# A change to a kernel

A Trainium2 kernel in raw Bass. Each change is traced through the code before it is run; then its result is given, and at the end why.

## The inputs

From the reference program:

~~~python
kernel_name = 'mk_xattn_ffn_d1_seqx_r4_10a197'
~~~

The reference program's inputs, by name, type and shape:

~~~text
x: float32 [16, 112, 256]
ctx_1024: float32 [16, 375, 256]
L0_xattn_w_sim: float32 [768]
L0_xattn_b_sim: float32 [1]
L0_xattn_W_qv: float32 [1024, 256]
L0_xattn_b_qv: float32 [256]
L0_ffn_ln1_w: float32 [4, 256]
L0_ffn_ln2_w: float32 [4, 256]
L0_ffn_wq: float32 [4, 256, 1024]
L0_ffn_wk: float32 [4, 256, 256]
L0_ffn_wv: float32 [4, 256, 256]
L0_ffn_wo: float32 [4, 1024, 256]
L0_ffn_wr: float32 [4, 256, 8]
L0_ffn_wg: float32 [4, 8, 256, 512]
L0_ffn_wu: float32 [4, 8, 256, 512]
L0_ffn_wd: float32 [4, 8, 512, 256]
~~~

## The kernel

This version passes the check below. Parts that the changes do not touch are left out, as marked.

~~~python
from contextlib import ExitStack
import concourse.bass as bass
from concourse import mybir
ALU = mybir.AluOpType
ACT = mybir.ActivationFunctionType
AX_X = mybir.AxisListType.X
F32 = mybir.dt.float32
BF16 = mybir.dt.bfloat16
U32 = mybir.dt.uint32
I32 = mybir.dt.int32
B, S, D = 16, 112, 256
CTX = 375
CR = 125
CB = CTX // CR
L, NH, NKV, HD = 4, 16, 4, 64
FF, E, TOPK = 512, 8, 2
KD = D // 128
GB = 4
GN = GB * S
# ... lines 20 to 24 left out
SLOT = 128
DECS = 5
PARTS = ((0, 9), (9, 16))
PN = max(z - a for a, z in PARTS)
WHOLE = -(-(PARTS[0][1] * S * TOPK - E * (SLOT - 1)) // SLOT)
NT = B * S * TOPK // SLOT + E - 1
TILES = ((NT + 1) // 2, NT // 2)
FIRST = PARTS[0][1] * S * TOPK // SLOT + E
NK = NT - E
MA = PARTS[0][1] * S // SLOT
MB = ((B - PARTS[0][1]) * S + SLOT - 1) // SLOT
HROWS = NT * SLOT
assert NT % 2 == 1 and WHOLE % 2 == 0
DX = D + 4
# ... lines 39 to 42 left out
C_ID, C_H = 0, 128
# ... lines 44 to 59 left out
def constants():
# ... lines 61 to 74 left out
    c[:, C_M:C_M + MA] = SLOT * (1 + np.arange(MA))
    c[:, C_T:C_T + NK] = np.arange(NK)
    c[:, C_G:C_G + E] = SLOT * (WHOLE + np.arange(E))
    c[:, C_TRI:C_END] = (np.arange(E)[None, :] <= np.arange(E)[:, None]).reshape(-1)
    for j in range(2):
        for part, n in ((0, 64), (1, S - 64)):
            row = 64 * part + np.arange(n)[:, None]
            c[64 * j:64 * j + n, C_ROWS + part * S:C_ROWS + part * S + S] = t[None, :] == row
            c[64 * j:64 * j + n, C_CAUSAL + part * S:C_CAUSAL + part * S + S] = np.where(t[None, :] < row, np.float32(NEG), np.float32(0))
    c[:, C_H:C_H + PN] = -0.5
    return c
class Steps:
    def __init__(self, engine, sem, base):
        self.engine, self.sem, self.base, self.n = engine, sem, base, 0
    def __call__(self, instruction):
        self.n += 1
        instruction.then_inc(self.sem, 1)
        self.engine.wait_ge(self.sem, self.base + self.n)
def xattn_ffn(nc, x, ctx_1024, w_sim, b_sim, W_qv, b_qv, ln1_w, ln2_w, wq, wk, wv, wo, wr, wg, wu, wd, const, out):
    with ExitStack() as stack:
        def sb(name, shape, dt=F32):
            return stack.enter_context(nc.sbuf_tensor(name, shape, dt))
        def sem(name):
            return stack.enter_context(nc.semaphore(name))
# ... lines 99 to 105 stand in the diff
        wd_s = arena[:, 16384:24576]
        at = [0]
        def part(width, p=128):
            at[0] += width
            assert at[0] <= 24576
# ... lines 111 to 136 left out
        y_in = sb("y_in", [S, 2, TOPK, D])
# ... lines 138 to 145 left out
        xe = [sb(f"xe{u}", [128, DX])[:, :] for u in range(2)]
        res_l = qk[0:S, 0:B * D].rearrange("p (b d) -> p b d", b=B)
        v_s = sb("v_s", [S, GB, NKV * HD])
        parena = sb("parena", [128, NH * S])
        prob = parena[0:S, :].rearrange("q (n k) -> q n k", n=NH)
        tarena = sb("tarena", [128, NKV * GN])
        probT = tarena[0:S, :].rearrange("k (n t) -> k n t", n=NKV)
        y_late = [arena[0:S, i * TOPK * D:(i + 1) * TOPK * D].rearrange("p (k d) -> p k d", k=TOPK) for i in range(B - PARTS[0][1])]
# ... lines 154 to 160 stand in the diff
        hidT = hidG[0].rearrange("p (c t) -> p c t", c=4)
        rope = [sb(f"rope{i}", [128, GN]) for i in range(2)]
# ... lines 163 to 165 left out
        ident = cst[:, C_ID:C_ID + 128]
# ... lines 167 to 179 left out
        route = sb("route", [S, (4 * PN * TOPK + 1) * E + PN * TOPK])
# ... lines 181 to 183 left out
        hot_all, jump_all, mask_all = (route_part(PN * TOPK * E) for _ in range(3))
        rank_all = route_part((PN * TOPK + 1) * E)
        idxf_all = route_part(PN * TOPK)
        oh_b = [sb(f"oh_b{h}", [S, (z - a) * TOPK + 2, E], BF16) for h, (a, z) in enumerate(PARTS)]
# ... lines 188 to 190 left out
        whole, over, first, jump = (sb(n, [S, E]) for n in ("whole", "over", "first", "jump"))
        posf = sb("posf", [S, PN * TOPK])
        posn = sb("posn", [S, PN * TOPK], U32)
        pos = sb("pos", [S, B, TOPK], U32)
        pos_x = sb("pos_x", [S, B, TOPK], U32)
        wts = sb("wts", [S, B, TOPK])
        tef = sb("tef", [1, NK - WHOLE, 2 * E])
        tes = sb("tes", [1, NK - WHOLE])
        tew = sb("tew", [1, NK - WHOLE])
# ... lines 200 to 210 left out
        ps = stack.enter_context(nc.psum_tensor("ps", [128, 8, 512], F32))
        ld_const, ld_const2, ld_xw, ld_ln = sem("ld_const"), sem("ld_const2"), sem("ld_xw"), sem("ld_ln")
        ld_dec = [sem(f"ld_dec{i}") for i in range(DECS)]
        ld_x = [sem(f"ld_x{i}") for i in range(4)]
        ld_wq = sem("ld_wq")
        ld_wo, ld_wv, ld_mw, ld_raw, aw_ready = (sem(n) for n in ("ld_wo", "ld_wv", "ld_mw", "ld_raw", "aw_ready"))
        ld_xe = [sem(f"ld_xe{i}") for i in range(2)]
# ... lines 218 to 223 stand in the diff
        scattered = [sem(f"scattered{i}") for i in range(2)]
        c_bf, z_ready = sem("c_bf"), sem("z_ready")
        enc_ready, xT_done, decT_ready, encT_ready, e3_ready = (sem(n) for n in ("enc_ready", "xT_done", "decT_ready", "encT_ready", "e3_ready"))
        sim_done, max_ready, exp_done, rec_ready, attn_ready, aT_done, aT_ready, hq_done, hq_ready = (sem(n) for n in (
            "sim_done", "max_ready", "exp_done", "rec_ready", "attn_ready", "aT_done", "aT_ready", "hq_done", "hq_ready"))
        bt_top, bt_exp, bt_row, bt_col, hc_ready, wm_ready = (sem(n) for n in (
            "bt_top", "bt_exp", "bt_row", "bt_col", "hc_ready", "wm_ready"))
        eh_ready, xb_ready, p_done, r_ready, x_ready = (sem(n) for n in ("eh_ready", "xb_ready", "p_done", "r_ready", "x_ready"))
        p_v, p_qk, p_sc, p_pt, p_ot, p_wo, p_t2, p_lg, p_t1, p_rt = (sem(n) for n in (
            "p_v", "p_qk", "p_sc", "p_pt", "p_ot", "p_wo", "p_t2", "p_lg", "p_t1", "p_rt"))
        a_v, a_exp, a_pt, a_ot, a_sq1, a_xn1, a_t1, a_sq2, a_t2, a_rt = (sem(n) for n in (
            "a_v", "a_exp", "a_pt", "a_ot", "a_sq1", "a_xn1", "a_t1", "a_sq2", "a_t2", "a_rt"))
        d_rope, d_max, d_norm, d_wo, d_lg, d_x, d_yr, d_oh, d_rt, d_pos, d_te, d_out, d_gate = (sem(n) for n in (
            "d_rope", "d_max", "d_norm", "d_wo", "d_lg", "d_x", "d_yr", "d_oh", "d_rt", "d_pos", "d_te", "d_out", "d_gate"))
        m_tx, m_g, m_u, m_th, m_dn, moe_done = (sem(n) for n in ("m_tx", "m_g", "m_u", "m_th", "m_dn", "moe_done"))
        m_xT, m_tanh, m_hT = (sem(n) for n in ("m_xT", "m_tanh", "m_hT"))
        m_r, m_h, m_y, m_z = (sem(n) for n in ("m_r", "m_h", "m_y", "m_z"))
        dv, dm, dx, passed = sem("dv"), sem("dm"), sem("dx"), sem("passed")
        g_eps, g_r1, g_r2, g_rope = (sem(n) for n in ("g_eps", "g_r1", "g_r2", "g_rope"))
        var_ready, factors_ready = ([sem(f"{n}{i}") for i in ("e", "o")] for n in ("var", "factors"))
        ZP = 112
        zero = tarena[0:ZP, 0:5 * DX].rearrange("p (r d) -> p r d", r=5)
        rows = ZP * 5
        ZERO_STORES = HROWS // rows
        assert HROWS % rows == 0
# ... lines 249 to 251 left out
        def alone(engine):
            engine.sem_inc(passed, 1)
# ... lines 254 to 259 left out
        def _(sp):
# ... lines 261 to 286 left out
            def layer_of(a, l):
                return a[l] if isinstance(l, int) else a[bass.ds(l, 1)].rearrange("a r c -> (a r) c")
# ... lines 289 to 295 left out
                quarter = layer_of(wo, l).rearrange("(p j i d) n -> j d p i n", p=2, j=2, i=4)[j]
                sp.dma_start(wo_s[64 * j:64 * j + 64, 4 * p:4 * p + 4, :], quarter[:, p]).then_inc(ld_wo, 16)
# ... lines 298 to 308 stand in the diff
            load_dec(7)
            load_dec(8)
# ... lines 311 to 322 left out
            def layer_io(l, last):
# ... lines 324 to 329 left out
                def load_tile(T, u, peeled=False):
                    if not peeled:
                        sp.wait_ge(m_r, l * NT + T - 1)
                        alone(sp)
                    sp.dma_start(xe[u], sorted_x[bass.ds((NT - 1) * SLOT - T * SLOT, SLOT), :]).then_inc(ld_xe[u], 16)
                def store_tile(T, u):
# ... lines 336 to 356 stand in the diff
                    sp.dma_start(out[gs].rearrange("b s d -> s b d"), x_sb[:, gs, 0:D]).then_inc(st_out, 16)
                def between(piece):
# ... lines 359 to 365 left out
                sp.wait_ge(scattered[0], (l + 1) * 16 * PARTS[0][1] * TOPK)
                load_tile(0, 0, True)
                load_tile(1, 1, True)
# ... lines 369 to 396 stand in the diff
                        store_rows(0)
                if last:
# ... lines 399 to 404 left out
        def _(pool):
            pool.memset(tarena[:, :], 0.0).then_inc(z_ready, 1)
# ... lines 407 to 411 left out
            assert ZERO_FROM >= 0
            eps = Steps(pool, g_eps, 0)
            def norm_factors(out, var, at=0):
                width = var.shape[-1]
                alone(pool)
# ... lines 417 to 432 left out
            def arrange_weights(n):
                pool.wait_ge(ld_raw, n * 16 * 2)
                alone(pool)
                for k in range(KD):
                    for h in range(2):
                        for a in range(2):
                            for p in range(2):
                                src = raw[:, k, 0:NH * HD].rearrange("x (p j i h a d) -> x p h a i j d", p=2, j=2, i=4, h=2, a=2)[:, p, h, a]
                                dst = wqk_s[:, k, 2 + 4 * p:6 + 4 * p, :].rearrange("x i (j a h d) -> x h a i j d", j=2, a=2, h=2)[:, h, a]
                                pool.tensor_copy(dst, src)
                            src = raw[:, k, NH * HD:(NH + NKV) * HD].rearrange("x (p j h a d) -> x h a p j d", p=2, j=2, h=2, a=2)[:, h, a]
                            dst = wqk_s[:, k, 0:2, :].rearrange("x p (j a h d) -> x h a p j d", j=2, a=2, h=2)[:, h, a]
                            last = pool.tensor_copy(dst, src)
                last.then_inc(aw_ready, 1)
            def gather(l, b):
                if b >= 2:
                    pool.wait_ge(d_yr, l * B + b - 1)
                alone(pool)
                for k in range(TOPK):
                    pool.indirect_dma_start(
                        out=y_in[:, b % 2, k, :], out_offset=None,
                        in_=sorted_y[0:FIRST * SLOT, :] if b < PARTS[0][1] else sorted_y,
                        in_offset=bass.IndirectOffsetOnAxis(ap=pos[:, b, k:k + 1], axis=0)).then_inc(gathered[b % 2], 16)
# ... lines 456 to 459 left out
            def out_factors(l, h):
                a, z = PARTS[h]
# ... lines 462 to 467 left out
            def stored(l, tiles):
                for u in range(2):
                    pool.wait_ge(st_ye[u], (l - 1) * 16 * TILES[u] + (tiles + 1 - u) // 2 * 16 + 16)
            SOONER = (3, 7)
            def attention(l):
                for b in range(B):
# ... lines 474 to 476 left out
                    if l and b + LEAD + 1 < B:
                        if b + LEAD + 1 == PARTS[0][1]:
# ... lines 479 to 487 left out
                    if b == PARTS[0][1]:
                        out_factors(l, 0)
            def scatter(h, b):
                for k in range(TOPK):
                    pool.indirect_dma_start(
                        out=sorted_x if h == 0 else sorted_x[0:HROWS - WHOLE * SLOT, :],
                        out_offset=bass.IndirectOffsetOnAxis(ap=pos_x[:, b, k:k + 1], axis=0),
                        in_=x_sb[:, b, :], in_offset=None).then_inc(scattered[h], 16)
            def scatter_first(l, a, z):
                if a == 0:
                    pool.wait_ge(d_pos, l * 2 + 1)
                    alone(pool)
                for b in range(a, z):
                    scatter(0, b)
            def move_rows(l):
                scatter_first(l, SOONER[1], PARTS[0][1])
                out_factors(l, 1)
                pool.wait_ge(d_pos, l * 2 + 2)
# ... lines 506 to 511 stand in the diff
                    gather(l, b)
                in_factors(l, 0)
# ... lines 514 to 519 left out
            for i in range(-4, B + 4):
# ... lines 521 to 536 left out
                if ZERO_FROM <= i < B:
                    n = i - ZERO_FROM
                    pool.dma_start(sorted_x[rows * n:rows * n + rows, :].rearrange("(r p) d -> p r d", p=ZP), zero).then_inc(st_zero, 16)
# ... lines 540 to 549 left out
            for b in range(PARTS[0][1]):
                gather(L, b)
            stored(L, NT)
            for b in range(PARTS[0][1], B):
                i = b - PARTS[0][1]
                for k in range(TOPK):
                    pool.indirect_dma_start(
                        out=y_late[i][:, k, :], out_offset=None, in_=sorted_y,
                        in_offset=bass.IndirectOffsetOnAxis(ap=pos[:, b, k:k + 1], axis=0)).then_inc(late[i], 16)
        @block.tensor
        def _(pe):
            pe.wait_ge(ld_const, 16)
            def turn(b):
                pe.wait_ge(ld_dec[b % DECS], (b // DECS + 1) * 16)
                for k in range(KD):
                    for c in range(CB):
                        last = pe.transpose(ps[:, k, c * CR:c * CR + CR],
                                            dec[b % DECS][:, c, :].rearrange("p (m k) -> p k m", k=KD)[:, k], ident[0:CR, 0:CR])
                    last.then_inc(xT_done, 1)
                pe.wait_ge(enc_ready, b + 1)
                for k in range(KD):
                    last = pe.transpose(ps[:, 2, k * S:k * S + S],
                                        enc[:, b, :].rearrange("p (m k) -> p k m", k=KD)[:, k], ident[0:S, 0:S])
# ... lines 573 to 581 left out
            def batt_rows(m):
                pe.wait_ge(max_ready, 4 * m + 4)
                return pe.transpose(ps[0:2, 4, BT_ROW:BT_ROW + S], simmax[:, 2 * m:2 * m + 2], ident[0:S, 0:S])
            def batt_columns(m):
# ... lines 586 to 588 left out
                return pe.transpose(ps[0:S, 4, BT_COL:BT_COL + 2], batt_row, ident[0:2, 0:2])
# ... lines 590 to 612 left out
            def project(b, half):
# ... lines 614 to 621 left out
                pieces = [(hqT[:, b % 4, k, :], wqv[:, 2 + k, :]) for k in range(KD)]
# ... lines 623 to 628 left out
            def norm_turn(l, g, k, bank, at):
                if k == 0:
                    pe.wait_ge(a_xn1, l * B + 2 * g + 2)
                for u in range(2):
                    last = pe.transpose(ps[:, bank, at + u * S:at + u * S + S],
                                        xn1[:, u, :].rearrange("p (m k) -> p k m", k=KD)[:, k], ident[0:S, 0:S])
# ... lines 635 to 666 left out
            def layer(l, last_layer):
                def turn_probs(b, unit):
# ... lines 669 to 673 left out
                    for i in range(4):
                        last = pe.transpose(ps[0:S, 4 + j, i * S:i * S + S], prob[:, p * 8 + j * 4 + i, :], ident[0:S, 0:S])
# ... lines 676 to 687 left out
                def turn_x(b):
                    pe.wait_ge(d_wo, l * B + b + 1)
                    for k in range(KD):
                        last = pe.transpose(ps[:, 7, k * S:k * S + S],
                                            x_sb[:, b, 0:D].rearrange("p (m k) -> p k m", k=KD)[:, k], ident[0:S, 0:S])
# ... lines 693 to 706 left out
                def count_rows(h, bank):
                    pe.wait_ge(d_oh, l * 2 + h + 1)
                    N = (PARTS[h][1] - PARTS[h][0]) * TOPK
# ... lines 710 to 713 left out
                        pe.matmul(ps[0:S, bank, RANKS + n * E:RANKS + out_w], ones_b[:, :], hot[:, E:E + out_w - n * E],
                                  start=False, stop=False)
# ... lines 716 to 722 stand in the diff
                        last = pe.transpose(ps[:, bank, k * SLOT:k * SLOT + SLOT],
                                            xe[u][:, 0:D].rearrange("p (m k) -> p k m", k=KD)[:, k], ident)
                    last.then_inc(m_tx, 1)
                def up(T, u, e, w, bank, done):
                    for k in range(KD):
# ... lines 728 to 750 stand in the diff
                    return pe.value_load(tile_e[0:1, bass.ds(T, 1)], min_val=0, max_val=E - 1)
                def early_turns(T):
                    n = l + 1
                    if T == AHEAD + 3:
# ... lines 755 to 757 left out
                    if T == AHEAD + 7:
                        norm_turn(n, 1, 0, 5, 256)
                    if T == AHEAD + 8:
                        pe.wait_ge(a_t1, n * B + 3)
                        norm_turn(n, 1, 1, 5, 256)
                def early_heads(T):
                    n, m = l + 1, T - AHEAD - 3
# ... lines 765 to 771 left out
                def iteration(b):
                    g, odd = b // 2, b % 2
                    more = g + 1 < NP
                    if b:
# ... lines 776 to 793 left out
                        if b == B - 1:
                            pe.wait_ge(ld_mw, (l + 1) * 16 * 3 * E)
                            pe.wait_ge(d_te, l * 2 + 1)
                            e0, e1 = expert_of(0), expert_of(1)
# ... lines 798 to 803 left out
                    else:
# ... lines 805 to 807 left out
                        elif more:
                            heads_of(l, g + 1, 2, 0)
                        else:
                            up(0, 0, e0, wg_s, 0, m_g)
# ... lines 812 to 820 left out
                    elif odd:
                        up(0, 0, e0, wu_s, 1, m_u)
# ... lines 823 to 829 left out
                    else:
                        pe.wait_ge(a_exp, l * 32 + 2 * b + 2)
                        if odd:
                            up(1, 1, e1, wg_s, 2, m_g)
# ... lines 834 to 847 left out
                def tile(T, u, n, first=False, early=False, end=False, count=False):
                    e = expert_of(T)
                    if not first:
# ... lines 851 to 856 stand in the diff
                    if early:
                        early_turns(T)
                    up(T, u, e, wu_s, 2 * u + 1, m_u)
                    if first:
                        turn_x(B - 1)
                    if not end:
                        turn_tile(T + 1, 1 - u, n)
                    if early:
                        early_heads(T)
# ... lines 866 to 880 stand in the diff
                tile(2, 0, 2, count=True)
                tile(3, 1, 3)
                for i in range(2, WHOLE // 2):
# ... lines 884 to 898 stand in the diff
                if i >= 3:
                    project(i - 3, 0)
# ... lines 901 to 942 left out
        def _(act):
# ... lines 944 to 957 left out
            def normalise(b, out):
                act.wait_ge(factors_ready[out], b + 1)
                src, dst, done = (res[:, b, :], x_sb[:, b, 0:D], x_ready) if out else (x_sb[:, b, 0:D], enc[:, b, :], enc_ready)
                act.activation(dst, src, ACT.Identity, bias=shift[out][:, b:b + 1], scale=rstd[out][:, b:b + 1]).then_inc(done, 1)
# ... lines 962 to 983 left out
            def square_in(l, b, first=False):
                if first:
# ... lines 986 to 997 left out
            def copy_in(l, g, k, bank, at, turned=2):
                act.wait_ge(p_t1, l * B + 2 * g + turned)
                if not isinstance(l, int):
                    alone(act)
                scale = ln1T[:, l, k:k + 1] if isinstance(l, int) else ln1T[:, bass.ds(l, 1), k]
# ... lines 1003 to 1015 left out
            def layer(l, last_layer):
# ... lines 1017 to 1028 left out
                def copy_out(b):
                    act.wait_ge(p_t2, l * B + b + 1)
                    alone(act)
                    for k in range(KD):
                        last = act.activation(x2T[:, k, :], ps[:, 7, k * S:k * S + S], ACT.Copy,
                                              scale=ln2T[:, bass.ds(l, 1), k])
                    last.then_inc(a_t2, 1)
                def gate_exponents(h):
                    act.wait_ge(d_gate, l * 2 + h + 1)
                    n = PARTS[h][1] - PARTS[h][0]
                    act.activation(gate[:, 1, 0:n], gate[:, 0, 0:n], ACT.Exp).then_inc(a_rt, 1)
                def copy_tile(T, u, bank=5):
                    act.wait_ge(m_tx, l * NT + T + 1)
                    alone(act)
                    for k in range(KD):
                        last = act.activation(xeT[u][:, k, :], ps[:, bank, k * SLOT:k * SLOT + SLOT], ACT.Copy,
                                              scale=ln2T[:, bass.ds(l, 1), k])
                    last.then_inc(m_xT, 1)
                def tanh(T, u):
                    act.wait_ge(m_g, l * NT + T + 1)
                    act.wait_ge(m_r, l * NT + T + 1)
# ... lines 1050 to 1058 stand in the diff
                    if b:
                        copy_outputs(b - 1, 0)
                        copy_outputs(b - 1, 1)
# ... lines 1062 to 1069 left out
                    else:
                        for u in range(2):
                            act.wait_ge(st_ye[u], l * 16 * TILES[u] + 16)
# ... lines 1073 to 1091 left out
                def early(T, place):
                    n, at = l + 1, T - AHEAD
# ... lines 1094 to 1113 left out
                            copy_in(n, 1, 1, 5, 256)
                def tile(T, u, first=False, ahead=False, end=False):
                    tanh(T, u)
# ... lines 1117 to 1122 stand in the diff
                        copy_tile(T + 1, 1 - u)
                    if ahead:
                        early(T, 1)
                for b in range(B):
# ... lines 1127 to 1144 stand in the diff
            act.dma_start(dec[0], ctx_1024[0].rearrange("(c p) d -> p c d", p=CR)).then_inc(ld_dec[0], 16)
            for i in range(-4, B):
# ... lines 1147 to 1154 left out
                if i >= 0:
# ... lines 1156 to 1158 left out
                    elif i:
# ... lines 1160 to 1198 left out
        def _(dve):
            step = Steps(dve, dx, 0)
            def spread_of(src, b, out):
                if b:
                    dve.wait_ge(var_ready[out], b)
                alone(dve)
                step(dve.bn_stats(stats[out], src))
                alone(dve)
# ... lines 1207 to 1260 left out
            def combine(step, l, b):
                rows = [y_in[:, b % 2, k, :] for k in range(TOPK)]
                if l == L and b >= PARTS[0][1]:
                    dve.wait_ge(late[b - PARTS[0][1]], 16 * TOPK)
                    rows = [y_late[b - PARTS[0][1]][:, k, :] for k in range(TOPK)]
                else:
                    dve.wait_ge(gathered[b % 2], (l - 1) * (16 * TOPK * B // 2) + (b // 2 + 1) * 16 * TOPK)
                row = x_sb[:, b, 0:D]
# ... lines 1269 to 1275 left out
            def rotate(step, l, g, m, bank, between=None):
# ... lines 1277 to 1287 left out
                dve.stream_shuffle(rope[m % 2][:, :], ps[:, bank, 0:GN], [(i + 16) % 32 for i in range(32)]).then_inc(step.sem, 1)
                step.n += 1
                dve.tensor_tensor(tokens(out_c), tokens(ps[:, bank, 0:GN]), bc(cst[:, C_COS:C_COS + S], 1, [128, GB, S]), ALU.mult)
                dve.wait_ge(step.sem, step.base + step.n)
                ins = dve.tensor_tensor(tokens(rope[m % 2][:, :]), tokens(rope[m % 2][:, :]),
                                        bc(cst[:, C_SIN:C_SIN + S], 1, [128, GB, S]), ALU.mult)
                if m == 0:
                    if between and g > 1:
                        ins.then_inc(step.sem, 1)
                        step.n += 1
                        between(2 * g - 3)
                        dve.wait_ge(step.sem, step.base + step.n)
# ... lines 1300 to 1308 left out
            def layer(l, last_layer):
# ... lines 1310 to 1363 left out
                def starts_of_first():
# ... lines 1365 to 1371 left out
                    dve.tensor_copy(tile_e[:, 0:WHOLE], tes[:, 0:WHOLE]).then_inc(d_te, 1)
# ... lines 1373 to 1415 left out
                def experts_of_later():
                    T = NK - WHOLE
                    step(dve.tensor_tensor(tef[:, :, :], bc(ends[0:1, :, :].rearrange("p a e -> p (a e)"), 1, [1, T, 2 * E]),
                                           bc(cst[0:1, C_T + WHOLE:C_T + NK], 2, [1, T, 2 * E]), ALU.is_le))
# ... lines 1420 to 1422 left out
                    dve.tensor_scalar(tile_e[:, WHOLE + E:NT], tes[:, :], float(E - 1), None, ALU.min).then_inc(d_te, 1)
                def places(h, rank):
                    b0, b1 = PARTS[h]
                    N = (b1 - b0) * TOPK
# ... lines 1427 to 1431 left out
                    step(dve.tensor_scalar(posn[:, 0:N], y, SLOT - 1, None, ALU.bitwise_and))
                    step(dve.tensor_scalar(posn[:, 0:N], posn[:, 0:N], 2.0, float((NT - 1) * SLOT), ALU.mult, ALU.add))
                    dve.tensor_tensor(x, posn[:, 0:N], y, ALU.subtract).then_inc(d_pos, 1)
                def gates(h):
                    b0, b1 = PARTS[h]
# ... lines 1437 to 1489 left out
                def copy_factors(T, u):
                    dve.wait_ge(m_tx, l * NT + T + 1)
                    dve.tensor_copy(er[:, u, :], xe[u][:, D + 1:D + 3]).then_inc(m_r, 1)
                def hidden(T, u):
# ... lines 1494 to 1496 left out
                    dve.wait_ge(m_u, l * NT + T + 1)
                    dve.scalar_tensor_tensor(out=hid, in0=th, scalar=er[:, u, 1:2], in1=ps[:, 2 * u + 1, :],
# ... lines 1499 to 1508 stand in the diff
                    dve.tensor_copy(ye[u], ps[:, 6, u * D:u * D + D]).then_inc(m_y, 1)
                def finish(b):
# ... lines 1511 to 1515 left out
                def early(T):
                    n, at = l + 1, T - AHEAD
                    if 3 <= at < 3 + LOADS:
                        rotate(step, n, 0, at - 3, 7)
                    if at < LEAD:
# ... lines 1521 to 1528 stand in the diff
                        choose(1)
# ... lines 1530 to 1536 stand in the diff
                    tile(i * 2 + 1, 1, i + 1)
                copy_factors(0, 0)
# ... lines 1539 to 1545 stand in the diff
                place_second()
                tile(3, 1, 2)
                tile(4, 0, 2)
# ... lines 1549 to 1556 stand in the diff
                    if last_layer and T > AHEAD:
                        finish(T - AHEAD - 1)
# ... lines 1559 to 1567 stand in the diff
                copy_result(NT - 1, 0, NT // 2 + 1)
                if last_layer:
                    for b in range(NT - 2 - AHEAD, B):
                        finish(b)
                else:
                    dve.wait_ge(m_y, (l + 1) * NT)
                    dve.sem_inc(moe_done, 1)
                    assert step.n == (DVE_LAYER if l else DVE_FIRST), step.n
            def startup():
                dve.wait_ge(ld_const2, 16)
                dve.wait_ge(z_ready, 4)
                dve.tensor_copy(tile_e[:, WHOLE:WHOLE + E], cst[0:1, C_E:C_E + E])
# ... lines 1580 to 1621 left out
            assert turns.n == DVE_LEAD
# ... lines 1623 to 1626 left out
BT_ROW, BT_COL, BT_HC = 3 * S, 4 * S, 4 * S + 2
X_PIECES = ((0, 1), (1, 4), (4, 8), (8, B))
# ... lines 1629 to 1635 stand in the diff
        "L0_ffn_wd"]
def kernel(**inputs):
# ... lines 1638 to 1645 left out
    for name, a in given.items():
        arrays[f"in_{name}_dram"] = a
        args.append(nc.dram_tensor(f"in_{name}_dram", a.shape, _mybir.dt.from_np(a.dtype), kind="ExternalInput").ap())
    args.append(nc.dram_tensor("out_0_dram", (B, S, D), _mybir.dt.float32, kind="ExternalOutput").ap())
# ... lines 1650 to 1652 left out
~~~

## The check

Each version is built for the chip and then run in the instruction-level simulator with its race detector on. The run must end, and the outputs must be finite and agree with the reference within bounds. A version can fail by a data race, a semaphore race, a deadlock, NaN or inf, wrong values, a read of memory that it has not written, or a refusal by the build. The simulator fills memory that was never written with NaN and refuses most reads of bytes that still belong to an earlier tile.

## Change 1, to the kernel above

~~~diff
--- before.py
+++ after.py
@@ -99,7 +99,7 @@
         sorted_x = nc.dram_tensor("sorted_x", [HROWS, DX], F32, kind="Internal").ap()
         sorted_y = nc.dram_tensor("sorted_y", [HROWS, D], F32, kind="Internal").ap()
         res_d = nc.dram_tensor("res_d", [S, B, D], F32, kind="Internal").ap()
-        hid_d = [nc.dram_tensor(f"hid_d{u}", [128, FF], F32, kind="Internal").ap() for u in range(2)]
+        hid_d = [nc.dram_tensor(f"hid_d{u}", [2, 128, 4, 64], F32, kind="Internal").ap() for u in range(2)]
         arena = sb("arena", [128, 3 * E * KD * FF])
         wg_s = arena[:, 0:8192]
         wu_s = arena[:, 8192:16384]
@@ -154,7 +154,7 @@
         xeT = [sb(f"xeT{u}", [128, KD, SLOT]) for u in range(2)]
         th = parena[:, 1024:1536]
         hid = parena[:, 512:1024]
-        hidB = tarena[:, 0:512]
+        hidB = [tarena[:, 0:512], parena[:, 0:512]]
         ye = [tarena[:, 1024 + 256 * u:1280 + 256 * u] for u in range(2)]
         oT = sb("oT", [128, 2, GN])
         hidG = [tarena[:, 512:1024], oT[:, :, :].rearrange("p a n -> p (a n)")[:, 0:512]]
@@ -218,6 +218,7 @@
         st_ye = [sem(f"st_ye{i}") for i in range(2)]
         st_hid = [sem(f"st_hid{i}") for i in range(2)]
         ld_hid = [sem(f"ld_hid{i}") for i in range(2)]
+        ld_late = [sem(f"ld_late{i}") for i in range(2)]
         st_res, st_zero, st_out, ld_res = sem("st_res"), sem("st_zero"), sem("st_out"), sem("ld_res")
         gathered = [sem(f"gathered{i}") for i in range(2)]
         late = [sem(f"late{b}") for b in range(PARTS[0][1], B)]
@@ -298,11 +299,11 @@
             def expert_weights(l):
                 for e in range(E):
                     sp.wait_ge(p_wo, l * B + e + 1)
-                    for w, s, k in ((wg, wg_s, KD), (wu, wu_s, KD), (wd, wd_s, 4)):
-                        src = w[l] if isinstance(l, int) else w[bass.ds(l, 1)].rearrange("a e r c -> (a e) r c")
-                        src = src.rearrange("e (p k) n -> p e k n", k=k)
-                        sp.dma_start(s[:, 1024 * e:1024 * e + 1024].rearrange("p (k n) -> p k n", k=k),
-                                     src[:, e]).then_inc(ld_mw, 16)
+                    for w, s in ((wg, wg_s), (wu, wu_s)):
+                        sp.dma_start(s[:, 1024 * e:1024 * e + 1024].rearrange("p (k n) -> p k n", k=KD),
+                                     w[l].rearrange("e (p k) n -> p e k n", k=KD)[:, e]).then_inc(ld_mw, 16)
+                    sp.dma_start(wd_s[:, 1024 * e:1024 * e + 1024].rearrange("p (h x) -> p h x", h=2),
+                                 wd[l].rearrange("e (h p w) n -> p e h (w n)", h=2, w=2)[:, e]).then_inc(ld_mw, 16)
             load_dec(5)
             load_dec(6)
             raw_weights(0)
@@ -336,21 +337,24 @@
                     sp.wait_ge(m_y, l * NT + T + 1)
                     sp.dma_start(sorted_y[bass.ds(T * SLOT, SLOT), :], ye[u]).then_inc(st_ye[u], 16)
                 def store_hidden(T, u, n):
-                    sp.wait_ge(m_z, l * (NT - 1) + T + 1)
+                    sp.wait_ge(m_z, l * 2 * HID + T - EARLY + 1)
                     alone(sp)
-                    if not (isinstance(T, int) and T < 2):
-                        sp.wait_ge(ld_hid[u], l * HID[u] * 64 + n * 64)
+                    if not (isinstance(T, int) and T < EARLY + 2):
+                        sp.wait_ge(ld_hid[u], l * HID * 16 + n * 16)
                         alone(sp)
-                    sp.dma_start(hid_d[u], hidB).then_inc(st_hid[u], 16)
+                    for r in range(4):
+                        sp.dma_start(hid_d[u][:, :, r, :].rearrange("h (c i) x -> i (h c) x", c=4),
+                                      hidB[u][32 * r:32 * r + 32, :].rearrange("i (g x) -> i g x", g=8)).then_inc(st_hid[u], 16)
                 def load_hidden(T, u, n):
-                    sp.wait_ge(st_hid[u], l * HID[u] * 16 + n * 16 + 16)
+                    sp.wait_ge(st_hid[u], l * HID * 64 + n * 64 + 64)
                     alone(sp)
-                    if not (isinstance(T, int) and T < 2):
+                    if isinstance(T, int) and T < EARLY + 2:
+                        sp.wait_ge(m_dn, l * NT + EARLY)
+                    else:
                         sp.wait_ge(m_dn, l * NT + T - 1)
-                        alone(sp)
-                    for c in range(4):
-                        sp.dma_start(hidG[u][32 * c:32 * c + 32, :].rearrange("i (r x) -> i r x", r=4),
-                                     hid_d[u][:, c * 128:c * 128 + 128].rearrange("(r i) x -> i r x", r=4)).then_inc(ld_hid[u], 16)
+                    alone(sp)
+                    sp.dma_start(hidG[u].rearrange("p (h x) -> p h x", h=2),
+                                  hid_d[u].rearrange("h p r x -> p h (r x)")).then_inc(ld_hid[u], 16)
                 def store_rows(g):
                     gs = slice(*OUT_PIECES[g])
                     sp.wait_ge(d_out, gs.stop)
@@ -369,28 +373,30 @@
                 if not last:
                     sp.wait_ge(p_v, l * NP + NP)
                     value_weights(l + 1)
-                def pair(i, first=False, pieces=False):
+                def pair(i, first=False, pieces=False, load=True, blocks=False):
                     for u in range(2):
-                        load_tile(i * 2 + u + 2, u)
+                        if load:
+                            load_tile(i * 2 + u + 2, u)
                         if pieces:
                             between(i * 2 + u)
-                        store_hidden(i * 2 + u, u, i)
+                        if blocks:
+                            store_hidden(i * 2 + u, u, i - EARLY // 2)
                         if not first:
                             store_tile(i * 2 + u - 2, u)
-                        load_hidden(i * 2 + u, u, i)
+                        if blocks:
+                            load_hidden(i * 2 + u, u, i - EARLY // 2)
                 pair(0, first=True, pieces=True)
                 pair(1, pieces=True)
                 for i in range(2, WHOLE // 2 - 1):
                     pair(i)
-                sp.wait_ge(scattered[1], (l + 1) * 16 * (B - PARTS[0][1]) * TOPK)
-                alone(sp)
-                with sp.Fori(WHOLE // 2 - 1, NT // 2 - 1) as i:
-                    pair(i)
+                pair(WHOLE // 2 - 1, load=False, blocks=True)
+                with sp.Fori(WHOLE // 2, NT // 2 - 1) as i:
+                    pair(i, blocks=True)
                 load_tile(NT - 1, 0)
                 for T in range(NT - 3, NT - 1):
-                    store_hidden(T, T % 2, T // 2)
+                    store_hidden(T, T % 2, T // 2 - EARLY // 2)
                     store_tile(T - 2, T % 2)
-                    load_hidden(T, T % 2, T // 2)
+                    load_hidden(T, T % 2, T // 2 - EARLY // 2)
                 for T in range(NT - 3, NT):
                     store_tile(T, T % 2)
                     if last and T == NT - 3:
@@ -506,6 +512,11 @@
                 alone(pool)
                 for b in range(*PARTS[1]):
                     scatter(1, b)
+                pool.wait_ge(scattered[1], (l + 1) * 16 * (B - PARTS[0][1]) * TOPK)
+                for u in range(2):
+                    pool.wait_ge(m_r, l * NT + WHOLE + u - 1)
+                    row = (NT - 1 - WHOLE - u) * SLOT
+                    pool.dma_start(xe[u], sorted_x[row:row + SLOT, :]).then_inc(ld_late[u], 16)
             def ahead(l):
                 stored(l, FIRST)
                 for b in range(4):
@@ -716,7 +727,11 @@
                     pe.matmul(ps[0:S, bank, RANKS:RANKS + out_w], low_b[:, :], hot[:, E:E + out_w], start=False, stop=True).then_inc(p_rt, 1)
                 wr_l = wr_s[:, bass.ds(l, 1), :, :].rearrange("p a k e -> p (a k) e")
                 def turn_tile(T, u, n, bank=5):
-                    pe.wait_ge(ld_xe[u], l * 16 * TILES[u] + n * 16)
+                    if isinstance(T, int) and WHOLE <= T < WHOLE + 2:
+                        pe.wait_ge(ld_late[u], (l + 1) * 16)
+                    else:
+                        late_one = 0 if isinstance(T, int) and T < WHOLE else 1
+                        pe.wait_ge(ld_xe[u], (l * (TILES[u] - 1) - late_one) * 16 + n * 16)
                     if not (isinstance(T, int) and T < 2):
                         pe.wait_ge(m_xT, l * NT + T)
                     for k in range(KD):
@@ -728,23 +743,27 @@
                         last = pe.matmul(ps[:, bank, :], xeT[u][:, k, :], w[:, bass.ds(e * 1024 + k * 512, 512)],
                                          start=(k == 0), stop=(k == KD - 1))
                     last.then_inc(done, 1)
-                def turn_last():
-                    pe.wait_ge(m_h, l * NT + NT)
+                def turn_hidden(T):
+                    n = l * (EARLY + 1) + min(T, EARLY)
+                    pe.wait_ge(m_h, l * NT + T + 1)
+                    if T:
+                        pe.wait_ge(m_hT, n)
                     for c in range(4):
                         last = pe.transpose(ps[:, 4, c * SLOT:c * SLOT + SLOT],
-                                            hid.rearrange("p (m c) -> p c m", c=4)[:, c], ident)
+                                            hid.rearrange("p (h m w) -> p h w m", h=2, w=2)[:, c // 2, c % 2], ident)
                     last.then_inc(m_th, 1)
                 def down(T, u, n, e):
-                    if isinstance(T, int) and T == NT - 1:
-                        pe.wait_ge(m_hT, l + 1)
+                    if n is None:
+                        pe.wait_ge(m_hT, l * (EARLY + 1) + min(T, EARLY) + 1)
                         rows = hidT
                     else:
-                        pe.wait_ge(ld_hid[u], l * HID[u] * 64 + n * 64)
-                        rows = hidG[u].rearrange("p (t c) -> p c t", c=4)
+                        pe.wait_ge(ld_hid[u], l * HID * 16 + n * 16)
+                        rows = hidG[u].rearrange("p (h t w) -> p h w t", h=2, w=2)
                     if not (isinstance(T, int) and T == 0):
                         pe.wait_ge(m_y, l * NT + T)
                     for c in range(4):
-                        last = pe.matmul(ps[:, 6, u * D:u * D + D], rows[:, c], wd_s[:, bass.ds(e * 1024 + c * D, D)],
+                        chunk = rows[:, c, :] if n is None else rows[:, c // 2, c % 2, :]
+                        last = pe.matmul(ps[:, 6, u * D:u * D + D], chunk, wd_s[:, bass.ds(e * 1024 + c * D, D)],
                                          start=(c == 0), stop=(c == 3))
                     last.then_inc(m_dn, 1)
                 def expert_of(T):
@@ -851,6 +870,8 @@
                         pe.wait_ge(m_xT, l * NT + T + 1)
                         pe.wait_ge(m_h, l * NT + T - 1)
                         up(T, u, e, wg_s, 2 * u, m_g)
+                        if isinstance(T, int) and T <= EARLY:
+                            turn_hidden(T - 1)
                     if count:
                         pe.wait_ge(d_lg, (l + 1) * B)
                         count_rows(1, 7)
@@ -866,15 +887,18 @@
                     if early and end:
                         pe.wait_ge(m_h, l * NT + NT - 1)
                         scores(l + 1, 0, 0)
+                    if isinstance(T, int) and T <= EARLY:
+                        down(T - 1, 1 - u, None, expert_of(T - 1))
+                    elif not (isinstance(T, int) and T == EARLY + 1):
+                        down(T - 2, u, n - 1 - u - EARLY // 2, expert_of(T - 2))
                     if first:
                         route_logits(B - 1)
-                    else:
-                        down(T - 2, u, n - 1 - u, expert_of(T - 2))
                 def pair(i):
                     tile(i * 2, 0, i + 1)
                     tile(i * 2 + 1, 1, i + 2)
                 for b in range(B):
                     iteration(b)
+                turn_hidden(0)
                 for p in range(2):
                     out_project(B - 1, p)
                 tile(1, 1, 2, first=True)
@@ -884,15 +908,16 @@
                     pair(i)
                 pe.wait_ge(d_te, l * 2 + 2)
                 alone(pe)
-                with pe.Fori(WHOLE // 2, AHEAD // 2) as i:
+                pair(WHOLE // 2)
+                with pe.Fori(WHOLE // 2 + 1, AHEAD // 2) as i:
                     pair(i)
                 for T in range(AHEAD, NT):
                     tile(T, T % 2, (T + 1) // 2 + 1, early=not last_layer, end=(T == NT - 1))
-                down(NT - 2, 1, NT // 2, expert_of(NT - 2))
-                turn_last()
+                down(NT - 2, 1, HID, expert_of(NT - 2))
+                turn_hidden(NT - 1)
                 if not last_layer:
                     scores(l + 1, 0, 1)
-                down(NT - 1, 0, 0, expert_of(NT - 1))
+                down(NT - 1, 0, None, expert_of(NT - 1))
             for i in range(-2, B):
                 if i + 1 >= 0 and i + 1 < B:
                     similar(i + 1)
@@ -1050,9 +1075,10 @@
                     if not (isinstance(T, int) and T == 0):
                         act.wait_ge(m_h, l * NT + T)
                     act.activation(th, ps[:, 2 * u, :], ACT.Tanh, scale=er[:, u, 0:1]).then_inc(m_tanh, 1)
-                def copy_last():
-                    act.wait_ge(m_th, l + 1)
-                    act.wait_ge(m_dn, l * NT + NT - 2)
+                def copy_hidden(T):
+                    act.wait_ge(m_th, l * (EARLY + 1) + min(T, EARLY) + 1)
+                    if T:
+                        act.wait_ge(m_dn, l * NT + (T if T < EARLY else T - 1))
                     act.activation(hidT, ps[:, 4, :].rearrange("p (c t) -> p c t", c=4), ACT.Copy).then_inc(m_hT, 1)
                 def iteration(b):
                     g, odd = b // 2, b % 2
@@ -1117,6 +1143,8 @@
                     if first:
                         copy_out(B - 1)
                         square_out(B - 1)
+                    elif isinstance(T, int) and T <= EARLY:
+                        copy_hidden(T - 1)
                     if ahead:
                         early(T, 0)
                     if not end:
@@ -1127,18 +1155,21 @@
                     iteration(b)
                 copy_outputs(B - 1, 0)
                 copy_outputs(B - 1, 1)
+                copy_hidden(0)
                 tile(1, 1, first=True)
                 tile(2, 0)
                 tile(3, 1)
                 gate_exponents(1)
-                with act.Fori(2, AHEAD // 2) as i:
+                for T in range(4, EARLY + 2):
+                    tile(T, T % 2)
+                with act.Fori(EARLY // 2 + 1, AHEAD // 2) as i:
                     tile(i * 2, 0)
                     tile(i * 2 + 1, 1)
                 for T in range(AHEAD, NT):
                     tile(T, T % 2, ahead=not last_layer, end=(T == NT - 1))
                 if not last_layer:
                     exponents(l + 1, 0, 0, 0, 2)
-                copy_last()
+                copy_hidden(NT - 1)
                 if not last_layer:
                     exponents(l + 1, 0, 0, 2, 8)
                     exponents(l + 1, 0, 1)
@@ -1499,10 +1530,10 @@
                                              op0=ALU.mult, op1=ALU.mult).then_inc(m_h, 1)
                 def blocks(T, u, n):
                     dve.wait_ge(m_h, l * NT + T + 1)
-                    if not (isinstance(T, int) and T == 0):
-                        dve.wait_ge(st_hid[1 - u], l * HID[1 - u] * 16 + n * 16)
-                    dve.transpose(hidB.rearrange("p (c j k) -> p c k j", c=4, k=4),
-                                  hid.rearrange("p (c i k) -> p c k i", c=4, k=4)).then_inc(m_z, 1)
+                    if not (isinstance(T, int) and T < EARLY + 2):
+                        dve.wait_ge(st_hid[u], l * HID * 64 + n * 64)
+                    dve.transpose(hidB[u].rearrange("p (g j w) -> p g w j", g=8, w=2),
+                                  hid.rearrange("p (g i w) -> p g w i", g=8, w=2)).then_inc(m_z, 1)
                 def copy_result(T, u, n):
                     dve.wait_ge(m_dn, l * NT + T + 1)
                     dve.wait_ge(st_ye[u], l * 16 * TILES[u] + n * 16)
@@ -1521,8 +1552,9 @@
                         rows_in(step, n, at)
                 def tile(T, u, n, first=False, count=False):
                     hidden(T, u)
-                    blocks(T, u, n)
                     copy_factors(T + 1, 1 - u)
+                    if not (isinstance(T, int) and T < EARLY):
+                        blocks(T, u, n - u - EARLY // 2)
                     if first:
                         take_logits(B - 1)
                         top_two(B - 1)
@@ -1530,7 +1562,9 @@
                     if count:
                         copy_ranks(1, 7)
                         tiles_of_second()
-                    if not first:
+                    if isinstance(T, int) and T <= EARLY:
+                        copy_result(T - 1, 1 - u, n)
+                    elif not (isinstance(T, int) and T == EARLY + 1):
                         copy_result(T - 2, u, n - u)
                 def pair(i):
                     tile(i * 2, 0, i)
@@ -1539,7 +1573,6 @@
                 hidden(0, 0)
                 copy_factors(1, 1)
                 add_attention(B - 1)
-                blocks(0, 0, 0)
                 tile(1, 1, 1, first=True)
                 factors(1)
                 tile(2, 0, 1, count=True)
@@ -1549,8 +1582,10 @@
                 experts_of_later()
                 tile(5, 1, 3)
                 gates(1)
+                for T in range(6, EARLY + 2):
+                    tile(T, T % 2, T // 2 + T % 2)
                 alone(dve)
-                with dve.Fori(3, AHEAD // 2) as i:
+                with dve.Fori(EARLY // 2 + 1, AHEAD // 2) as i:
                     pair(i)
                 for T in range(AHEAD, NT - 1):
                     tile(T, T % 2, T // 2 + T % 2)
@@ -1559,9 +1594,9 @@
                     if not last_layer:
                         early(T)
                 hidden(NT - 1, 0)
+                copy_result(NT - 3, 0, NT // 2)
                 if not last_layer:
                     maxima(step, l + 1, 0, 0)
-                copy_result(NT - 3, 0, NT // 2)
                 copy_result(NT - 2, 1, NT // 2)
                 if not last_layer:
                     maxima(step, l + 1, 0, 1)
@@ -1629,7 +1664,9 @@
 HEAD_STEP = B - LOADS
 RANK_STEP = PARTS[0][1] + 1
 AHEAD = NT - 9
-HID = (NT // 2, NT // 2)
+EARLY = 6
+HID = (NT - 1 - EARLY) // 2
+assert EARLY % 2 == 0 and EARLY + 2 == WHOLE
 assert AHEAD > FIRST and AHEAD % 2 == 0
 _INS = ["x", "ctx_1024", "L0_xattn_w_sim", "L0_xattn_b_sim", "L0_xattn_W_qv", "L0_xattn_b_qv", "L0_ffn_ln1_w",
         "L0_ffn_ln2_w", "L0_ffn_wq", "L0_ffn_wk", "L0_ffn_wv", "L0_ffn_wo", "L0_ffn_wr", "L0_ffn_wg", "L0_ffn_wu",
~~~

### Trace

1. Hunks in order.
 - `hid_d` becomes [2,128,4,64].
 - `hidB` becomes two buffers, `tarena[0:512]` and `parena[0:512]`.
 - `ld_late` is added.
 - `expert_weights` indexes `w[l]` and gives `wd_s` an (h, w) row order.
 - SP `store_hidden`/`load_hidden` use four stores and one load, with new counts.
 - SP `pair` loses the loads of tiles 8 and 9 and the `scattered[1]` wait.
 - Pool loads tiles 8 and 9.
 - PE gains `turn_hidden` (bank 4) and new `turn_tile`/`down` waits, and the `down` of tiles 0..5 runs in the next tile.
 - ACT gains `copy_hidden`.
 - DVE changes `blocks`, `copy_result` and the tail order.
 - `EARLY` and `HID` are set.

2. Constants: WHOLE = ceil(1000/128) = 8, NT = 28+7 = 35, TILES = (18,17), FIRST = 23, AHEAD = 26, EARLY = 6, HID = 14. The assert 6+2 == 8 holds.

3. Layout. `blocks` puts hid[32r+j, 64g+2i+w] at hidB[32r+i, 64g+2j+w]. The store with g = 4h+c puts it at hid_d[h, 32c+i, r, 2j+w]. The load gives hidG[p, 256h+2t+w] = hidden[t, 256h+2p+w]. `wd_s` holds row 256h+2p+w at column 256(2h+w). `down` takes c//2 = h and c%2 = w, so they agree. The early path takes `"p (h m w) -> p h w m"`, the same feature order.

4. `w[l]` replaces an `isinstance` branch. Can l be a register here? The call sites and the builder's indexing rule are left out, so this stays a small build risk only.

5. x loads. SP issues 17 even and 16 odd loads per layer, matching `l * (TILES[u] - 1)`. Tiles from 10 on subtract one. Tile 8 is turned in tile(7) and tile 9 in tile(8); both are Python ints in PE, tile 9 because `pair(WHOLE // 2)` is unrolled, so both take the `ld_late` wait at (l+1)*16. Pool waits m_r >= 7 and 8, i.e. factors of tiles 6 and 7 copied, and those wait `m_tx`; xe[u] is free.

6. Does SP read `sorted_x` for tile 10 before the second scatter? `load_tile(10)` waits m_r >= 9, the factors of tile 8. Those wait m_tx(8), then `ld_late[0]`, which Pool issues after the full `scattered[1]` count. Ordered.

7. Counts for m_hT and m_th: six early copies and one last, 7 per layer. T=0 needs 1, T=5 needs 6, and T=34 needs 7 for `down`. ACT calls `copy_hidden` at 0, then in tiles 2..6 for 1..5, then 34. Equal.
 st_hid: four stores of 16 make 64. At T=8, n = 4-0-3 = 1, so it waits 64, the store of tile 6. At T=9, n = 5-1-3 = 1.
 ld_hid: tile 8 runs `down(6, 0, 1)`, tile 9 `down(7, 1, 1)`, tile 34 `down(32, 0, 14)`, then `down(33, 1, 14)`. Each buffer takes 14 loads. m_z: 28 per layer. Closed.

8. `copy_result`: tile(1,1,1) gives (0,0,1), tile(2,0,1) gives (1,1,1), tile(6,0,3) gives (5,1,3), tile 7 none, tile 8 (6,0,4). The st_ye thresholds keep the form T//2+1. Tile 1's `down(0)` needs m_hT 1, produced by ACT before its tile(1). SP's store(3) is issued before `copy_result(5)` needs it; `store_hidden(6)` needs only m_z. No cycle.

9. Could hidden(T) overwrite `hid` before PE transposes tile T-1? hidden(T) waits m_u(T), and PE issues `turn_hidden(T - 1)` before `up(..., m_u)`. The Trainium skill says matmuls complete in program order. Ordered. The hidT/hidG[0] handover at T=6 waits `m_dn, l * NT + EARLY`, all six early downs.

10. Bank 4 at `turn_hidden(0)`: `turn_probs` used banks 4 and 5 before. The banks of `out_project` are left out, so nothing is claimed. Bank 6 for `down(0)`: `turn_x(B - 1)` waits d_wo first, so the last attention addition is over.

11. Now hidB[1] = `parena[:, 0:512]`. `prob` is the same memory: head n occupies 112n to 112n+112. Before the change hid and th used only 512:1536, so columns 0:512 were free in the expert phase. Who writes prob near the end? ACT runs `exponents(l + 1, 0, 0, 0, 2)` before `copy_hidden(NT - 1)`. Its body is left out, but with `turn_probs` reading `prob[:, p * 8 + j * 4 + i, :]`, the range 0,2 of half 0 fits heads 0 and 1, columns 0:224.

12. The last reader of hidB[1] is the store of tile 33, four SP DMAs counted on st_hid[1]. What orders its completion before those exponents? DVE: blocks(33), then hidden(34) waiting m_u(34), then `copy_result(NT - 3, ...)` waiting the down of tile 32, then `maxima`. The down of tile 32 needs ld_hid[0] only. PE's `scores(l + 1, 0, 0)` waits m_h for tile 33, before blocks(33) even runs. None of these waits contains st_hid[1]. The only waiter for this last store is SP's `load_hidden(33)`, whose load feeds `down(NT - 2, 1, HID, ...)`, after the scores and after down(32).

13. Does the second piece close? `exponents(l + 1, 0, 0, 2, 8)` follows `copy_hidden(NT - 1)`, which waits m_th from `turn_hidden(NT - 1)`, issued after down(33). That piece is ordered behind the store. The first piece stands before that wait, and moving `copy_result(NT-3)` ahead of `maxima` adds a link to tile 32, not to tile 33.

14. Can program order on SP rescue it? SP issues store(32), load(32), then store(33). Waiting for load(32) says nothing about store(33), which is issued later; the Trainium skill's DMA page says only the full completion count orders a DMA against its users. So the DMA read of `parena[0:512]` and the ACT write are unordered in each layer but the last.

15. Weighing. Indices, counts and layout agree throughout. The one fault found is the overlay of hidB[1] on the first prob heads at the layer's end; the destination of `exponents` is inferred, so a pass stays possible. Next comes the `w[l]` build risk. The forecast is a data race between the tile-33 hidden store and the next layer's first exponents.

Verdict before the run: it fails with a data race (chance of passing: 44 in 100).

### Result

The version failed with a data race.

~~~text
RaceCondition: Single-core race (core 0)
WRITE(parena) without proper synchronization with prior op READ(parena) that updates st_hid1 to 848, but this WRITE only waited on st_hid1 >= 832. The prior op is SDMA packets on HWDGE queue of SP (qSPDynamicHW) engines 0,1,2,3,4,5,6,7,8,9,10,11,12,13,14,15 (#270 on engine 0).
Prior Instruction I-326 :  SP DMACopy out=[dt.float32@hid_d1_set:[[256, 32], [8192, 8], [1, 64]]] in=[dt.float32@parena_set:[[1792, 32], [64, 8], [1, 64]]] queue=qSPDynamicHW mode=Copy oob_is_err=True cce_op=AluOpType.bypass single_packet=False ant_dge_precooked=True  update:S[st_hid1]+=16
Current Instruction I-18379 : ACT Activation wait:S[d_max]>=33 out=[dt.float32@parena_set:[[1792, 112], [1, 112]], dt.float32@rsum_set:[[32, 112], [1, 1]]] in=[dt.float32@ps_set+1024:[[4096, 112], [1, 112]], dt.float32@nmax_set:[[32, 112], [1, 1]], 0.125, 0] func=ActivationFunctionType.Exp 
~~~

## Trying a fix

Steps 11 to 14 found this: the read that takes `st_hid1` to 848 is tile 33's first store, while 832 is the thirteen earlier block stores at 64 each, and the ACT write is the next layer's first exponent. That write needs all 14, 896 per layer.

~~~diff
--- before.py
+++ after.py
@@ -1169,4 +1169,5 @@
                     tile(T, T % 2, ahead=not last_layer, end=(T == NT - 1))
                 if not last_layer:
+                    act.wait_ge(st_hid[1], (l + 1) * HID * 64)
                     exponents(l + 1, 0, 0, 0, 2)
                 copy_hidden(NT - 1)
~~~

The wait counts every store from `hidB[1]` before ACT writes `parena`. It should not deadlock: store 33 needs `blocks(33)`, load 31 and work up to tile 32, none of which needs these exponents. The next increment of `st_hid[1]` follows ACT's later tanh, so the count is not raced. The remaining risk is a fault later in the next layer, or wrong values, which the first stop hid; a pass is likely. Chance of passing: 84 in 100.

The patched version passed the check.

The run confirms that the wait cures the fault in the simulator; the patched version was not run on a chip. The reads of `parena` must now end before the write. It gives up only the overlap of tile 33's block store with the first exponents, and keeps the rest of the change. That the next increment follows ACT's tanh rests on left-out lines of `hidden`.

## Why change 1 failed

An engine that is to overwrite a buffer knows that a DMA's read of it has ended once the DMA's semaphore has its full count, through its own wait or through a chain of waits. A reuse wait inside the loop, as in `blocks`, covers the previous store, so the last store needs some wait that covers it before the next phase writes the memory. Before the change, `hidB` lay in `tarena` alone, and the hidden-block stores did not read the first 512 columns of `parena`.

A chip is exposed too, since on the Trainium skill's DMA page only the full completion count shows that a DMA has finished; an early write could store exponents as hidden values. Not run.

The trace in hindsight. The forecast was right, and by the true cause. Steps 11 and 12 decided it: the overlay on `prob`, then the missing completion wait. Step 12 is false in "None of these waits contains st_hid[1]": `blocks(33)` waits for 13 × 64 = 832, and that wait is in the chain, but it is one store (64) short of 896. Its "needs ld_hid[0] only" is false too: `down` also waits `m_y, l * NT + T`, the result of tile 31 copied, which again reaches only the store of tile 31.

Step 11 inferred the destination of `exponents` from `turn_probs`; the message confirms a write of 112 columns of `parena`. Step 4's doubt about `w[l]` is settled by the build. Step 10 left open the banks of `out_project`; the patched version keeps those lines and passes in the simulator.

To carry over. When a staging buffer is moved onto memory that the next phase writes, find the wait that covers the last DMA read of it: a reuse wait inside the loop covers only the store before, here 832 of 896.
